# A change to a kernel

A Trainium2 kernel in Tile for eight cores. Each change is traced through the code before it is run; then its result is given, and at the end why.

## The inputs

From the reference program:

~~~python
kernel_name = 'mk_adaln_ffn_d2_seqx_r4_14c0d7'
~~~

The reference program's inputs, by name, type and shape, before any split over the cores:

~~~text
x: bfloat16 [8, 256, 256]
cond_8: bfloat16 [8, 8]
L0_cond_W_base: bfloat16 [256, 256]
L0_cond_b_base: bfloat16 [256]
L0_cond_As: bfloat16 [8, 16, 256]
L0_cond_Bs: bfloat16 [8, 256, 16]
L0_ffn_ln_g: bfloat16 [256]
L0_ffn_ln_b: bfloat16 [256]
L0_ffn_aw1: bfloat16 [256, 1024]
L0_ffn_ab1: bfloat16 [1024]
L0_ffn_aw2: bfloat16 [1024, 256]
L0_ffn_ab2: bfloat16 [256]
L0_ffn_gate_w: bfloat16 [256, 6]
L0_ffn_gate_b: bfloat16 [6]
L0_ffn_ew1: bfloat16 [6, 256, 512]
L0_ffn_eb1: bfloat16 [6, 512]
L0_ffn_ew2: bfloat16 [6, 512, 256]
L0_ffn_eb2: bfloat16 [6, 256]
L0_ffn_gens: bfloat16 [4, 256, 256]
L0_ffn_gc_w: bfloat16 [512, 1]
L0_ffn_gc_b: bfloat16 [1]
L1_cond_weight: bfloat16 [8, 256, 256]
L1_cond_mask: bfloat16 [256, 256]
L1_cond_bias: bfloat16 [256]
L1_ffn_router_w: bfloat16 [256, 14]
L1_ffn_rms_w: bfloat16 [14, 256]
L1_ffn_w1: bfloat16 [14, 256, 512]
L1_ffn_w2: bfloat16 [14, 512, 256]
L1_ffn_rms_w_s: bfloat16 [2, 256]
L1_ffn_w1_s: bfloat16 [2, 256, 512]
L1_ffn_w2_s: bfloat16 [2, 512, 256]
~~~

## The kernel

This version passes the check below. Parts that the changes do not touch are left out, as marked.

~~~python
import concourse.bass as bass
import concourse.tile as tile
from concourse import mybir
from concourse.masks import make_identity
from concourse.kernels.custom_comms.mesh import tile_mesh_allgather_device
F32 = mybir.dt.float32
BF = mybir.dt.bfloat16
AF = mybir.ActivationFunctionType
OP = mybir.AluOpType
GROUPS = [list(range(8))]
SQUARINGS = 5
def input_shard_spec():
    return {
        "x": (("core_a", "core_b", "hbm"), None, None),
        "cond_8": (("core_a", "core_b", "hbm"), None),
        "L0_ffn_gens": (("core_a", "core_b"), None, None),
    }
def kernel(tc, ins, outs):
    nc = tc.nc
    out = outs[0]
    ins = {k: v[:] for k, v in ins.items()}
    from contextlib import ExitStack
    with ExitStack() as ctx:
        cst = ctx.enter_context(tc.sbuf_pool(name="cst", bufs=1))
        wrk = ctx.enter_context(tc.sbuf_pool(name="wrk", bufs=2))
        psH = ctx.enter_context(tc.psum_pool(name="psH", bufs=5))
        psO = ctx.enter_context(tc.psum_pool(name="psO", bufs=3))
        psM = psO
        def ct(shape, dt, name):
            return cst.tile(shape, dt, name=name, tag=name)
        ident = ct([128, 128], BF, "ident")
# ... lines 32 to 34 left out
        vp = nc.vector.partition_id()
        vch = vp % 2
        vtr = (vp // 2 + 1) % 2
# ... lines 38 to 44 left out
        wb_sb = ct([128, 2, 256], BF, "wb_sb")
# ... lines 46 to 51 left out
        rowb = ct([128, 1280], BF, "rowb")
# ... lines 53 to 55 left out
        eb2p = ct([128, 256], BF, "eb2p")
        nc.vector.memset(eb2p[:], 0.0)
        sel0 = ct([128, 128], BF, "sel0")
# ... lines 59 to 68 left out
        gw = ct([128, 2, 6], BF, "gw")
# ... lines 70 to 80 left out
        lw = ct([128, 8, 2, 256], BF, "lw")
        msk = ct([128, 2, 256], BF, "msk")
# ... lines 83 to 100 left out
        DEPTH = 4
        hist = []
        for dst, src in big:
            i_ = nc.sync.dma_start(out=dst, in_=src)
            if len(hist) >= DEPTH:
                tc.add_manual_dep(i_.ins, hist[-DEPTH].ins.name, mybir.DependencyInfo(mybir.DependencyClass.Sync, mybir.DependencyReason.DATA), reason="pace")
# ... lines 107 to 116 left out
        nc.gpsimd.dma_start(out=rw[:], in_=ins["L1_ffn_router_w"].rearrange("(c p) e -> p c e", p=128))
        def mm(o, l, r, s, e):
            nc.tensor.matmul(o, lhsT=l, rhs=r, start=s, stop=e)
        def tps(dst, src):
            nc.tensor.transpose(dst, src, ident[:])
        def copy_v(dst, src):
            nc.vector.tensor_copy(dst, src)
        def copy_s(dst, src):
            nc.scalar.copy(dst, src)
        def transpose256(src, name):
            ps = psM.tile([128, 2, 256], BF, name=name, tag="o")
            for c in range(2):
                for m in range(2):
                    tps(ps[:, c, m * 128:(m + 1) * 128], src[:, m, c * 128:(c + 1) * 128])
            return ps
        sc = 2.0 ** -SQUARINGS
        def ew(name, tag=None, bufs=1):
            return cst.tile([128, 2, 2, 256], BF, name=name, tag=tag or name, bufs=bufs)
        def sst(o, a, s, b):
            nc.vector.scalar_tensor_tensor(out=o, in0=a, scalar=s, in1=b, op0=OP.mult, op1=OP.add)
        A = ew("A")
        A4 = ew("A4")
        iblk = ct([128, 2, 256], BF, "iblk")
        def expm_start():
            nc.vector.tensor_scalar(out=A[:, :, 0], in0=g_sb[:], scalar1=sc, scalar2=None, op0=OP.mult)
            ps = transpose256(g_sb, "ps_gT")
            nc.vector.tensor_scalar(out=A[:, :, 1], in0=ps[:], scalar1=sc, scalar2=None, op0=OP.mult)
            nc.vector.tensor_scalar(out=A4[:, :, 0, :], in0=A[:, :, 0, :], scalar1=4.0, scalar2=None, op0=OP.mult)
            nc.gpsimd.memset(iblk[:], 0.0)
            for m in range(2):
                nc.gpsimd.tensor_copy(iblk[:, m, m * 128:(m + 1) * 128], ident[:])
        def prod(X, Ys, name):
            p_ = [psH.tile([128, 256], F32, name=f"{name}{m}", tag="h") for m in range(2)]
            for m in range(2):
                for k in range(2):
                    for n, Y in enumerate(Ys):
                        mm(p_[m][:], X[:, k, 1, m * 128:(m + 1) * 128], Y[:, k, 0, :],
                           k == 0 and n == 0, k == 1 and n == len(Ys) - 1)
            return p_
        def twin(X, name):
            pt = psM.tile([128, 2, 256], BF, name=name, tag="o")
            for m in range(2):
                for c in range(2):
                    tps(pt[:, c, m * 128:(m + 1) * 128], X[:, m, 0, c * 128:(c + 1) * 128])
            for c in range(2):
                nc.scalar.copy(X[:, c, 1, :], pt[:, c, :])
        def expm():
            p_ = prod(A, [A], "ps_a2")
            a2 = ew("a2")
            for m in range(2):
                nc.vector.tensor_copy(a2[:, m, 0, :], p_[m][:])
            yield
            twin(a2, "ps_a2T")
            W = cst.tile([128, 2, 256], F32, name="W", tag="W")
            sst(W[:], a2[:, :, 0], 0.5, A[:, :, 0])
            yield
            p_ = prod(a2, [A4, a2], "ps_y")
            E = ew("E0", "xe", 2)
            for m in range(2):
                sst(E[:, m, 0, :], p_[m][:], 1.0 / 24, W[:, m, :])
            yield
            twin(E, "ps_ET")
            yield
            for s in range(SQUARINGS - 1):
                p_ = prod(E, [E], f"ps_s{s}")
                nE = ew(f"E{s + 1}", "xe", 2)
                for m in range(2):
                    sst(nE[:, m, 0, :], E[:, m, 0, :], 2.0, p_[m][:])
                yield
                twin(nE, f"ps_E{s}T")
                E = nE
                yield
            selL = ct([128, 2, 128], BF, "selL")
            selR = ct([128, 2, 256], BF, "selR")
            q_ = ct([128, 256], F32, "q_")
            nc.vector.tensor_copy(selL[:], E[:].rearrange("p k i (c f) -> p k (i c) f", f=128)[:, :, bass.ds((1 - vtr) * 2 + vch, 1), :].rearrange("p k a f -> p k (a f)"))
            nc.vector.tensor_copy(selR[:], E[:, :, bass.ds(vtr, 1), :].rearrange("p k a f -> p k (a f)"))
            sst(q_[:], E[:].rearrange("p k i f -> p (k i) f")[:, bass.ds(vch * 2 + vtr, 1), :].rearrange("p a f -> p (a f)"), 2.0,
                iblk[:, bass.ds(vch, 1), :].rearrange("p a f -> p (a f)"))
            yield
            pl_ = psH.tile([128, 256], F32, name="ps_last", tag="h")
            for k in range(2):
                mm(pl_[:], selL[:, k, :], selR[:, k, :], k == 0, k == 1)
            emine = ct([128, 256], BF, "emine")
            nc.vector.tensor_tensor(out=emine[:], in0=pl_[:], in1=q_[:], op=OP.add)
            tile_mesh_allgather_device(tc, eall[:], emine[:], "R p f -> S p R f", replica_groups=GROUPS)
            yield
        eall = ct([128, 8, 256], BF, "eall")
        xT = ct([128, 2, 256], BF, "xT")
        wbT = ct([128, 2, 256], BF, "wbT")
# ... lines 207 to 212 left out
        nhalf = ct([128, 1], F32, "nhalf")
        nc.vector.memset(nhalf[:], -0.5)
        def cond_ab():
            ps = psM.tile([128, 2, 128], BF, name="ps_as", tag="o")
            for c in range(2):
                tps(ps[:, c, :], as_sb[:, c * 128:(c + 1) * 128])
            copy_s(asT[:], ps[:])
            ps = psM.tile([128, 2, 128], BF, name="ps_bs", tag="o")
            for c in range(2):
                tps(ps[:, c, :], bs_sb[:, c].rearrange("p e r -> p (e r)"))
            nc.scalar.mul(wer2[:], wer[:], 2.0)
            copy_s(bsT[:], ps[:].rearrange("p a b -> p (a b)"))
        def cond_h():
            ps = psM.tile([128, 256], F32, name="ps_h", tag="o")
            for c in range(2):
                mm(ps[:], asT[:, c, :], xT[:, c, :], c == 0, c == 1)
            nc.scalar.mul(hT[:], ps[:], wer2[:])
        def small_a():
            ps = psM.tile([128, 128], BF, name="ps_rowsA", tag="o")
            tps(ps[:], rowsA[:])
            copy_v(cpk[:], ps[:, 0:16])
        st = [dict(), dict()]
        def l0_head(t):
            S = st[t]
            ts = slice(t * 128, (t + 1) * 128)
            py = psO.tile([128, 256], F32, name=f"py{t}", tag="o")
            for c in range(2):
                mm(py[:], xT[:, c, ts], wbT[:, c, :], c == 0, False)
            mm(py[:], hT[:, ts], bsT[:], False, False)
            mm(py[:], sel0[:], rowb[:, 0:256], False, True)
            yield
            bst = wrk.tile([128, 6], F32, name="bst", tag="bst")
            nc.vector.bn_stats(bst[:], py[:])
            mv = ct([128, 2], F32, f"mv{t}")
            nc.vector.bn_aggr(mv[:], bst[:])
            rstd = ct([128, 1], F32, f"rstd{t}")
            nc.vector.tensor_scalar(out=rstd[:], in0=mv[:, 1:2], scalar1=1e-5, scalar2=None, op0=OP.add)
            nc.gpsimd.tensor_tensor(out=rstd[:], in0=rstd[:], in1=nhalf[:], op=OP.pow)
            yield
            z = wrk.tile([128, 256], BF, name="z", tag="z")
            nc.vector.tensor_scalar(out=z[:], in0=py[:], scalar1=mv[:, 0:1], scalar2=rstd[:], op0=OP.subtract, op1=OP.mult)
            res = ct([128, 256], F32, f"res{t}")
            nc.vector.tensor_tensor(out=res[:], in0=py[:], in1=x_sb[:, t, :], op=OP.add)
            yield
            pz = psM.tile([128, 2, 128], BF, name=f"pz{t}", tag="o")
            xn = ct([128, 2, 128], BF, f"xn{t}")
            for c in range(2):
                tps(pz[:, c, :], z[:, c * 128:(c + 1) * 128])
            for c in range(2):
                nc.vector.tensor_scalar(out=xn[:, c, :], in0=pz[:, c, :], scalar1=cpk[:, c:c + 1], scalar2=cpk[:, 2 + c:3 + c], op0=OP.mult, op1=OP.add)
            S["xn"], S["res"], S["mv"], S["rstd"] = xn, res, mv, rstd
            yield
        vv = ct([128, 2, 12], BF, "vv")
        kk = ct([128, 3, 6], F32, "kk")
        def hilo(dst, src_f32, n):
            nc.vector.tensor_copy(dst[..., 0:n], src_f32)
            nc.vector.tensor_tensor(out=dst[..., n:2 * n], in0=src_f32, in1=dst[..., 0:n], op=OP.subtract)
        def router_consts():
            ggf = ct([128, 2, 6], F32, "ggf")
            for c in range(2):
                nc.vector.tensor_scalar(out=ggf[:, c, :], in0=gw[:, c, :], scalar1=cpk[:, c:c + 1], scalar2=None, op0=OP.mult)
            gg = ct([128, 2, 12], BF, "gg")
            hilo(gg, ggf[:], 6)
            bb = ct([128, 2, 3, 128], BF, "bb")
            for c in range(2):
                nc.gpsimd.tensor_copy(bb[:, c, 0, :], cpk[:, 12 + c:13 + c].to_broadcast([128, 128]))
                nc.gpsimd.memset(bb[:, c, 1, :], 1.0)
                nc.gpsimd.tensor_copy(bb[:, c, 2, :], cpk[:, 2 + c:3 + c].to_broadcast([128, 128]))
            yield
            ps = psM.tile([128, 12], F32, name="ps_u", tag="o")
            for c in range(2):
                mm(ps[:], bs_sb[:, c].rearrange("p e r -> p (e r)"), gg[:, c, :], c == 0, c == 1)
            uf = ct([128, 6], F32, "uf")
            copy_v(uf[:], ps[:, 0:6])
            nc.vector.tensor_tensor(out=uf[:], in0=uf[:], in1=ps[:, 6:12], op=OP.add)
            nc.vector.tensor_scalar(out=uf[:], in0=uf[:], scalar1=wer2[:], scalar2=None, op0=OP.mult)
            uu = ct([128, 12], BF, "uu")
            hilo(uu, uf[:], 6)
            yield
            vf = ct([128, 2, 6], F32, "vf")
            ps = psM.tile([128, 2, 12], F32, name="ps_v", tag="o")
            for k in range(2):
                for c in range(2):
                    mm(ps[:, k, :], wb_sb[:, c, k * 128:(k + 1) * 128], gg[:, c, :], c == 0, False)
                mm(ps[:, k, :], as_sb[:, k * 128:(k + 1) * 128], uu[:], False, True)
            copy_v(vf[:], ps[:, :, 0:6])
            nc.vector.tensor_tensor(out=vf[:], in0=vf[:], in1=ps[:, :, 6:12], op=OP.add)
            hilo(vv, vf[:], 6)
            yield
            ps = psM.tile([128, 3, 12], F32, name="ps_k", tag="o")
            for j in range(2):
                for c in range(2):
                    mm(ps[:, j, :], bb[:, c, j, :], gg[:, c, :], c == 0, c == 1)
            for c in range(2):
                mm(ps[:, 2, 0:6], bb[:, c, 2, :], gw[:, c, :], c == 0, False)
            mm(ps[:, 2, 0:6], sel0[:], rowb[:, 1024:1030], False, True)
            copy_v(kk[:], ps[:, :, 0:6])
            nc.vector.tensor_tensor(out=kk[:, 0:2, :], in0=kk[:, 0:2, :], in1=ps[:, 0:2, 6:12], op=OP.add)
            yield
        def l0_router(t):
            S = st[t]
            ts = slice(t * 128, (t + 1) * 128)
            mv, rstd = S["mv"], S["rstd"]
            pl = psM.tile([128, 12], F32, name=f"pl{t}", tag="o")
            for c in range(2):
                mm(pl[:], xT[:, c, ts], vv[:, c, :], c == 0, c == 1)
            lg = ct([128, 8], F32, f"lg{t}")
            nc.vector.memset(lg[:, 6:8], -1e30)
            tmp = wrk.tile([128, 6], F32, name="ltmp", tag="ltmp")
            nc.vector.tensor_tensor(out=tmp[:], in0=pl[:, 0:6], in1=kk[:, 0, :], op=OP.add)
            nc.vector.tensor_tensor(out=tmp[:], in0=tmp[:], in1=pl[:, 6:12], op=OP.add)
            tm2 = wrk.tile([128, 6], F32, name="ltm2", tag="ltm2")
            nc.vector.tensor_scalar(out=tm2[:], in0=kk[:, 1, :], scalar1=mv[:, 0:1], scalar2=None, op0=OP.mult)
            nc.vector.tensor_tensor(out=tmp[:], in0=tmp[:], in1=tm2[:], op=OP.subtract)
            nc.vector.scalar_tensor_tensor(out=lg[:, 0:6], in0=tmp[:], scalar=rstd[:], in1=kk[:, 2, :], op0=OP.mult, op1=OP.add)
            m8 = wrk.tile([128, 8], F32, name="m8", tag="m8")
            nc.vector.max(m8[:], lg[:])
            d = wrk.tile([128, 1], F32, name="d", tag="d")
            nc.vector.tensor_tensor(out=d[:], in0=m8[:, 0:1], in1=m8[:, 1:2], op=OP.subtract)
            th = wrk.tile([128, 1], F32, name="th", tag="th")
            nc.scalar.activation(th[:], d[:], AF.Tanh, scale=0.5)
            yield
            w2_ = wrk.tile([128, 1], F32, name="w2_", tag="w2_")
            nc.vector.tensor_scalar(out=w2_[:], in0=th[:], scalar1=-0.5, scalar2=0.5, op0=OP.mult, op1=OP.add)
            ge2 = wrk.tile([128, 6], F32, name="ge2", tag="ge2")
            nc.vector.tensor_scalar(out=ge2[:], in0=lg[:, 0:6], scalar1=m8[:, 1:2], scalar2=w2_[:], op0=OP.is_ge, op1=OP.mult)
            ge1 = wrk.tile([128, 6], F32, name="ge1", tag="ge1")
            nc.vector.tensor_scalar(out=ge1[:], in0=lg[:, 0:6], scalar1=m8[:, 0:1], scalar2=th[:], op0=OP.is_ge, op1=OP.mult)
            wf = ct([128, 6], F32, f"wf{t}")
            nc.vector.tensor_tensor(out=wf[:], in0=ge1[:], in1=ge2[:], op=OP.add)
            wp = ct([128, 128], BF, f"wp{t}")
            nc.gpsimd.memset(wp[:], 0.0)
            copy_v(wp[:, 0:6], wf[:])
            yield
            pwT = psM.tile([128, 128], BF, name=f"pwT{t}", tag="o")
            tps(pwT[:], wp[:])
            wT = ct([128, 128], BF, f"wT{t}")
            copy_v(wT[:], pwT[:])
            S["wf"], S["wT"] = wf, wT
            yield
        def gelu_chunks(hh, p_, cols, j0, n):
            for j in range(n):
                nc.scalar.activation(hh[:, j0 + j, :], p_[:, j, :], AF.Gelu, bias=cols[:, j:j + 1])
        def l0_ffn(t):
            S = st[t]
            xn = S["xn"]
            ah = wrk.tile([128, 8, 128], BF, name="ah", tag="ah")
            acc = ct([128, 256], F32, f"macc{t}")
            nb = ct([128, 256], BF, f"nb{t}")
            S["nb"] = nb
            hid = {}
            def first(u):
                p_ = psH.tile([128, 4, 128], F32, name=f"ph{t}{u}", tag="h")
                for j in range(4):
                    for c in range(2):
                        w = aw1[:, c, (u * 4 + j) * 128:(u * 4 + j + 1) * 128] if u < 2 else ew1[u - 2][:, c, j * 128:(j + 1) * 128]
                        mm(p_[:, j, :], w, xn[:, c, :], c == 0, c == 1)
                if u < 2:
                    gelu_chunks(ah, p_, cpk[:, 4 + u * 4:8 + u * 4], u * 4, 4)
                else:
                    hid[u] = wrk.tile([128, 4, 128], BF, name="hh", tag="hh", bufs=4)
                    gelu_chunks(hid[u], p_, cpb[:, (u - 2) * 4:(u - 2) * 4 + 4], 0, 4)
            def second(u):
                if u == 0:
                    S["pa"] = psO.tile([128, 256], F32, name=f"pa{t}", tag="o")
                if u < 2:
                    pa = S["pa"]
                    for j in range(4):
                        mm(pa[:], ah[:, u * 4 + j, :], aw2[:, u * 4 + j, :], u == 0 and j == 0, False)
                    if u == 1:
                        mm(pa[:], sel0[:], rowb[:, 768:1024], False, True)
                        ab = ct([128, 256], F32, f"ab{t}")
                        copy_v(ab[:], pa[:])
                        ra = ct([128, 256], F32, f"ra{t}")
                        nc.vector.tensor_tensor(out=ra[:], in0=pa[:], in1=S["res"][:], op=OP.add)
                        S["ab"], S["ra"] = ab, ra
                        pw = psO.tile([128, 256], F32, name=f"pm{t}", tag="o")
                        mm(pw[:], S["wT"][:], eb2p[:], True, True)
                        copy_v(acc[:], pw[:])
                    return
                e = u - 2
                po = psO.tile([128, 256], F32, name=f"pmo{t}{e}", tag="o")
                for j in range(4):
                    mm(po[:], hid[u][:, j, :], ew2[e][:, j, :], j == 0, j == 3)
                dst = nb if e == 5 else acc
                nc.vector.scalar_tensor_tensor(out=dst[:], in0=po[:], scalar=S["wf"][:, e:e + 1], in1=acc[:], op0=OP.mult, op1=OP.add)
            first(0)
            yield
            first(1)
            yield
            for u in range(8):
                if u + 2 < 8:
                    first(u + 2)
                    yield
                second(u)
                yield
        def small_b():
            ps = psM.tile([128, 128], BF, name="ps_rowsB", tag="o")
            tps(ps[:], rowsB[:])
            copy_v(cpb[:], ps[:, 0:56])
        cbf = ct([128, 8], F32, "cbf")
        gcbh = ct([128, 1], F32, "gcbh")
        gcB = ct([128, 2, 256], BF, "gcB")
        def gate_consts():
            nc.vector.tensor_scalar(out=gcbh[:], in0=gcb[:], scalar1=0.5, scalar2=None, op0=OP.mult)
            ps = psM.tile([128, 2, 256], F32, name="ps_gc", tag="o")
            mm(ps[:].rearrange("p a b -> p (a b)"), sel0[:], rowg[:], True, True)
            copy_s(gcB[:], ps[:])
        rr = ct([128, 2, 257], BF, "rr")
        def rotation():
            def pr(L, R, name):
                p_ = psH.tile([128, 2, 256], F32, name=name, tag="h")
                for m in range(2):
                    for k in range(2):
                        mm(p_[:, m, :], L(k)[:, m * 128:(m + 1) * 128], R(k), k == 0 and m == 0, k == 1 and m == 1)
                return p_
            r01T = ct([128, 2, 256], BF, "r01T")
            r23 = ct([128, 2, 256], BF, "r23")
            a_ = pr(lambda k: eall[:, 2 + k, :], lambda k: eall[:, k, :], "ps_r01")
            b_ = pr(lambda k: eall[:, 4 + k, :], lambda k: eall[:, 6 + k, :], "ps_r23")
            copy_s(r01T[:], a_[:])
            copy_v(r23[:], b_[:])
            yield
            c_ = pr(lambda k: r01T[:, k, :], lambda k: r23[:, k, :], "ps_r")
            copy_v(rr[:, :, 0:256], c_[:])
            rg = ct([128, 2], F32, "rg")
            junk = ct([128, 256], F32, "rgj")
            for k in range(2):
                nc.vector.tensor_tensor_reduce(out=junk[:], in0=c_[:, k, :], in1=gcB[:, 1, :], scale=1.0, scalar=0.0, op0=OP.mult, op1=OP.add, accum_out=rg[:, k:k + 1])
            copy_v(rr[:, :, 256:257], rg[:].unsqueeze(2))
            yield
        def gate_pre(t):
            S = st[t]
            la = ct([128, 1], F32, f"la{t}")
            junk = wrk.tile([128, 256], F32, name="laj", tag="laj")
            nc.vector.tensor_tensor_reduce(out=junk[:], in0=S["ab"][:], in1=gcB[:, 0, :], scale=0.5, scalar=gcbh[:], op0=OP.mult, op1=OP.add, accum_out=la[:])
            S["la"] = la
        def l0_tail(t):
            S = st[t]
            nb = S["nb"]
            pn = psM.tile([128, 2, 128], BF, name=f"pnT{t}", tag="o")
            for c in range(2):
                tps(pn[:, c, :], nb[:, c * 128:(c + 1) * 128])
            nT = ct([128, 2, 128], BF, f"nT{t}")
            copy_v(nT[:], pn[:])
            yield
            pd = psM.tile([128, 257], F32, name=f"pd{t}", tag="o")
            for c in range(2):
                mm(pd[:], nT[:, c, :], rr[:, c, :], c == 0, c == 1)
            th = wrk.tile([128, 1], F32, name="gth", tag="gth")
            nc.scalar.activation(th[:], pd[:, 256:257], AF.Tanh, bias=S["la"][:], scale=0.5)
            df = wrk.tile([128, 256], F32, name="df", tag="df")
            nc.vector.tensor_tensor(out=df[:], in0=pd[:, 0:256], in1=S["ab"][:], op=OP.subtract)
            yield
            g = wrk.tile([128, 1], F32, name="gg_", tag="gg_")
            nc.vector.tensor_scalar(out=g[:], in0=th[:], scalar1=0.5, scalar2=0.5, op0=OP.mult, op1=OP.add)
            x1b = wrk.tile([128, 256], BF, name="x1b", tag="x1b")
            nc.vector.scalar_tensor_tensor(out=x1b[:], in0=df[:], scalar=g[:], in1=S["ra"][:], op0=OP.mult, op1=OP.add)
            x1 = ct([128, 256], F32, f"x1{t}")
            nc.vector.scalar_tensor_tensor(out=x1[:], in0=df[:], scalar=g[:], in1=S["ra"][:], op0=OP.mult, op1=OP.add)
            yield
            px = psM.tile([128, 2, 128], BF, name=f"pxT{t}", tag="o")
            for c in range(2):
                tps(px[:, c, :], x1b[:, c * 128:(c + 1) * 128])
            x1T = ct([128, 2, 128], BF, f"x1T{t}")
            copy_v(x1T[:], px[:])
            S["x1"], S["x1T"] = x1, x1T
            yield
        wbt = ct([128, 2, 256], BF, "wbt")
        def l1_weights():
            copy_v(cbf[:], cb[:])
            acc = ct([128, 2, 256], F32, "wacc")
            nc.vector.tensor_scalar(out=acc[:], in0=lw[:, 0], scalar1=cbf[:, 0:1], scalar2=None, op0=OP.mult)
            for g in range(1, 8):
                yield
                nc.vector.scalar_tensor_tensor(out=acc[:], in0=lw[:, g], scalar=cbf[:, g:g + 1], in1=acc[:], op0=OP.mult, op1=OP.add)
            wbo = ct([128, 2, 256], BF, "wbo")
            nc.vector.tensor_tensor(out=wbo[:], in0=acc[:], in1=msk[:], op=OP.mult)
            yield
            copy_v(wbt[:], transpose256(wbo, "ps_wbt")[:])
            yield
        def scaled(t, e):
            k = 52 + e * 2 if e < 2 else 24 + (e - 2) * 2
            xs = wrk.tile([128, 2, 128], BF, name="xs", tag="xs", bufs=4)
            xh = st[t]["xh"]
            nc.vector.tensor_scalar(out=xs[:, 0, :], in0=xh[:, 0, :], scalar1=cpb[:, k:k + 1], scalar2=None, op0=OP.mult)
            nc.gpsimd.tensor_scalar(out=xs[:, 1, :], in0=xh[:, 1, :], scalar1=cpb[:, k + 1:k + 2], scalar2=None, op0=OP.mult)
            return xs
        def l1_head(t):
            S = st[t]
            py = psM.tile([128, 256], F32, name=f"py1{t}", tag="o")
            for c in range(2):
                mm(py[:], S["x1T"][:, c, :], wbt[:, c, :], c == 0, False)
            mm(py[:], sel0[:], rowb[:, 256:512], False, True)
            junk = wrk.tile([128, 256], BF, name="junk", tag="junk")
            ms = ct([128, 1], F32, f"ms{t}")
            nc.scalar.activation(junk[:], py[:], AF.Square, accum_out=ms[:])
            yield
            nc.vector.tensor_scalar(out=ms[:], in0=ms[:], scalar1=1.0 / 256, scalar2=1.1920929e-07, op0=OP.mult, op1=OP.add)
            rs = ct([128, 1], F32, f"rs{t}")
            nc.gpsimd.tensor_tensor(out=rs[:], in0=ms[:], in1=nhalf[:], op=OP.pow)
            yield
            yield
            z = wrk.tile([128, 256], BF, name="z1", tag="z")
            nc.vector.tensor_scalar(out=z[:], in0=py[:], scalar1=rs[:], scalar2=None, op0=OP.mult)
            yield
            pz = psM.tile([128, 2, 128], BF, name=f"pz1{t}", tag="o")
            for c in range(2):
                tps(pz[:, c, :], z[:, c * 128:(c + 1) * 128])
            xh = ct([128, 2, 128], BF, f"xh{t}")
            copy_v(xh[:], pz[:])
            S["xh"] = xh
            S["ms"], S["rs"] = ms, rs
            yield
        def l1_router(t):
            S = st[t]
            xh, ms, rs = S["xh"], S["ms"], S["rs"]
            pl = psM.tile([128, 14], F32, name=f"pl1{t}", tag="o")
            for c in range(2):
                mm(pl[:], xh[:, c, :], rw[:, c, :], c == 0, c == 1)
            sd = wrk.tile([128, 1], F32, name="sd", tag="sd")
# ... lines 534 to 536 left out
            m8 = wrk.tile([128, 8], F32, name="m81", tag="m8")
# ... lines 538 to 540 left out
            dd = wrk.tile([128, 15], F32, name="dd", tag="dd")
            nc.vector.tensor_scalar(out=dd[:], in0=lg[:, 0:15], scalar1=m8[:, 0:1], scalar2=-0.5, op0=OP.subtract, op1=OP.mult)
            u = wrk.tile([128, 15], F32, name="u", tag="u")
            nc.scalar.activation(u[:], dd[:], AF.Tanh)
            yield
            den = wrk.tile([128, 15], F32, name="den", tag="den")
            nc.vector.tensor_scalar(out=den[:], in0=u[:], scalar1=1.0, scalar2=None, op0=OP.add)
            nc.vector.reciprocal(den[:], den[:])
            num = wrk.tile([128, 15], F32, name="num", tag="num")
            nc.vector.tensor_scalar(out=num[:], in0=u[:], scalar1=-1.0, scalar2=1.0, op0=OP.mult, op1=OP.add)
            ex = wrk.tile([128, 15], F32, name="ex", tag="ex")
            nc.vector.tensor_tensor(out=ex[:], in0=num[:], in1=den[:], op=OP.mult)
            zs = wrk.tile([128, 1], F32, name="zs", tag="zs")
            nc.vector.reduce_sum(zs[:], ex[:, 0:14], axis=mybir.AxisListType.X)
            s1_ = wrk.tile([128, 1], F32, name="s1_", tag="s1_")
# ... lines 556 to 558 left out
            mk = wrk.tile([128, 14], F32, name="mk", tag="mk")
# ... lines 560 to 564 left out
        def l1_ffn(t):
            S = st[t]
            acc = ct([128, 256], F32, f"acc{t}")
            xs, hid = {}, {}
            def first(e):
                p_ = psH.tile([128, 4, 128], F32, name=f"p1h{t}{e}", tag="h")
                for j in range(4):
                    for c in range(2):
                        mm(p_[:, j, :], w1[e][:, c, j * 128:(j + 1) * 128], xs[e][:, c, :], c == 0, c == 1)
                hid[e] = wrk.tile([128, 4, 128], BF, name="h1", tag="hh", bufs=4)
                nc.scalar.activation(hid[e][:], p_[:], AF.Silu)
            def second(e):
                if e != 1:
                    S["po"] = psO.tile([128, 256], F32, name=f"po{t}{e}", tag="o")
                po = S["po"]
                for j in range(4):
                    mm(po[:], hid[e][:, j, :], w2[e][:, j, :], e != 1 and j == 0, e >= 1 and j == 3)
                if e == 1:
                    nc.vector.tensor_tensor(out=acc[:], in0=po[:], in1=S["x1"][:], op=OP.add)
                elif e >= 2:
                    S["fin"] = acc if e < 15 else ct([128, 256], BF, f"fin{t}")
                    nc.vector.scalar_tensor_tensor(out=S["fin"][:], in0=po[:], scalar=S["wt"][:, e - 2:e - 1], in1=acc[:], op0=OP.mult, op1=OP.add)
# ... lines 587 to 603 left out
            yield
        def seq(*gens):
            for g in gens:
                if isinstance(g, int):
                    for _ in range(g):
                        yield
                else:
                    yield from g
        def call(f, *a):
            f(*a)
            yield
        def lazy(f, *a):
            yield from f(*a)
        def step(*gens):
            for g in gens:
                next(g, None)
        def run(main, *sides):
            for _ in main:
                step(*sides)
        def drain(*gens):
            for g in gens:
                for _ in g:
                    pass
        def rowsT():
            small_a()
            yield
        with tc.manual_schedule(engines={mybir.EngineType.PE, mybir.EngineType.Activation, mybir.EngineType.DVE, mybir.EngineType.Pool}):
            expm_start()
            copy_s(xT[:], transpose256(x_sb, "ps_xT")[:])
            copy_s(wbT[:], transpose256(wb_sb, "ps_wbT")[:])
            X = expm()
            H0, H1 = l0_head(0), l0_head(1)
            cond_ab()
            step(X)
            cond_h()
            step(X)
            step(H0)
            small_a()
            step(H0, X, H1, H0, H1, X, H0, X, H1, H0, X, H1)
            RC = seq(lazy(router_consts), lazy(l0_router, 0), lazy(l0_router, 1))
            step(RC, X, RC, H1, X)
            small_b()
            side = seq(call(gate_consts), 6, call(gate_pre, 0))
            LW = seq(9, l1_weights())
            run(l0_ffn(0), X, RC, side, LW)
# ... lines 649 to 658 left out
~~~

## The check

Each version is built for the chip and then run in the instruction-level simulator with its race detector on. The run must end, and the outputs must be finite and agree with the reference within bounds. A version can fail by a data race, a semaphore race, a deadlock, NaN or inf, wrong values, a read of memory that it has not written, or a refusal by the build. The simulator fills memory that was never written with NaN and refuses most reads of bytes that still belong to an earlier tile. Tile gives a tile its slot at its first write; tiles of one tag take their slots in the order in which the code first writes them, while other ready work may be reordered; a deadlock over slots is found when the kernel is built.

## Change 1, to the kernel above

~~~diff
--- before.py
+++ after.py
@@ -23,8 +23,8 @@
     with ExitStack() as ctx:
         cst = ctx.enter_context(tc.sbuf_pool(name="cst", bufs=1))
         wrk = ctx.enter_context(tc.sbuf_pool(name="wrk", bufs=2))
-        psH = ctx.enter_context(tc.psum_pool(name="psH", bufs=5))
-        psO = ctx.enter_context(tc.psum_pool(name="psO", bufs=3))
+        psH = ctx.enter_context(tc.psum_pool(name="psH", bufs=4))
+        psO = ctx.enter_context(tc.psum_pool(name="psO", bufs=4))
         psM = psO
         def ct(shape, dt, name):
             return cst.tile(shape, dt, name=name, tag=name)
@@ -32,9 +32,6 @@
         make_identity(nc, ident[:])
         warm = ct([128, 1], F32, "warm")
         nc.vector.memset(warm[:], 0.0)
-        vp = nc.vector.partition_id()
-        vch = vp % 2
-        vtr = (vp // 2 + 1) % 2
         wer = ct([128, 1], BF, "wer")
         nc.gpsimd.dma_start(out=wer[:], in_=ins["cond_8"][0].unsqueeze(1).to_broadcast([8, 16]).unsqueeze(2))
         r2 = lambda ap: ap.rearrange("(c p) -> c p", p=128)
@@ -137,21 +134,25 @@
         A = ew("A")
         A4 = ew("A4")
         iblk = ct([128, 2, 256], BF, "iblk")
+        idn = {k: ct([128, 128], BF, f"id{k}") for k in (2, 12, 24)}
+        core = {}
         def expm_start():
             nc.vector.tensor_scalar(out=A[:, :, 0], in0=g_sb[:], scalar1=sc, scalar2=None, op0=OP.mult)
             ps = transpose256(g_sb, "ps_gT")
             nc.vector.tensor_scalar(out=A[:, :, 1], in0=ps[:], scalar1=sc, scalar2=None, op0=OP.mult)
             nc.vector.tensor_scalar(out=A4[:, :, 0, :], in0=A[:, :, 0, :], scalar1=4.0, scalar2=None, op0=OP.mult)
+            for k in (12, 24, 2):
+                nc.gpsimd.tensor_scalar(out=idn[k][:], in0=ident[:], scalar1=float(k), scalar2=None, op0=OP.mult)
             nc.gpsimd.memset(iblk[:], 0.0)
             for m in range(2):
                 nc.gpsimd.tensor_copy(iblk[:, m, m * 128:(m + 1) * 128], ident[:])
-        def prod(X, Ys, name):
+        def prod(X, Ys, name, adds=(), adds1=()):
             p_ = [psH.tile([128, 256], F32, name=f"{name}{m}", tag="h") for m in range(2)]
             for m in range(2):
-                for k in range(2):
-                    for n, Y in enumerate(Ys):
-                        mm(p_[m][:], X[:, k, 1, m * 128:(m + 1) * 128], Y[:, k, 0, :],
-                           k == 0 and n == 0, k == 1 and n == len(Ys) - 1)
+                ops = [(X[:, k, 1, m * 128:(m + 1) * 128], Y[:, k, 0, :]) for k in range(2) for Y in Ys]
+                ops += [(w[:], Z[:, m, 0, :]) for w, Z in tuple(adds) + (tuple(adds1) if m else ())]
+                for n, (l, r) in enumerate(ops):
+                    mm(p_[m][:], l, r, n == 0, n == len(ops) - 1)
             return p_
         def twin(X, name):
             pt = psM.tile([128, 2, 256], BF, name=name, tag="o")
@@ -163,29 +164,28 @@
         def expm():
             p_ = prod(A, [A], "ps_a2")
             a2 = ew("a2")
-            for m in range(2):
-                nc.vector.tensor_copy(a2[:, m, 0, :], p_[m][:])
+            copy_v(a2[:, 0, 0, :], p_[0][:])
+            copy_s(a2[:, 1, 0, :], p_[1][:])
             yield
             twin(a2, "ps_a2T")
-            W = cst.tile([128, 2, 256], F32, name="W", tag="W")
-            sst(W[:], a2[:, :, 0], 0.5, A[:, :, 0])
-            yield
-            p_ = prod(a2, [A4, a2], "ps_y")
+            yield
+            p_ = prod(a2, [A4, a2], "ps_y", adds=((idn[24], A), (idn[12], a2)))
             E = ew("E0", "xe", 2)
-            for m in range(2):
-                sst(E[:, m, 0, :], p_[m][:], 1.0 / 24, W[:, m, :])
+            nc.vector.tensor_scalar(out=E[:, 0, 0, :], in0=p_[0][:], scalar1=1.0 / 24, scalar2=None, op0=OP.mult)
+            nc.scalar.mul(E[:, 1, 0, :], p_[1][:], 1.0 / 24)
             yield
             twin(E, "ps_ET")
             yield
             for s in range(SQUARINGS - 1):
-                p_ = prod(E, [E], f"ps_s{s}")
+                p_ = prod(E, [E], f"ps_s{s}", adds1=((idn[2], E),))
                 nE = ew(f"E{s + 1}", "xe", 2)
-                for m in range(2):
-                    sst(nE[:, m, 0, :], E[:, m, 0, :], 2.0, p_[m][:])
+                sst(nE[:, 0, 0, :], E[:, 0, 0, :], 2.0, p_[0][:])
+                copy_s(nE[:, 1, 0, :], p_[1][:])
                 yield
                 twin(nE, f"ps_E{s}T")
                 E = nE
                 yield
+            vch, vtr = core["ch"], core["tr"]
             selL = ct([128, 2, 128], BF, "selL")
             selR = ct([128, 2, 256], BF, "selR")
             q_ = ct([128, 256], F32, "q_")
@@ -212,11 +212,12 @@
         cpb = ct([128, 56], F32, "cpb")
         nhalf = ct([128, 1], F32, "nhalf")
         nc.vector.memset(nhalf[:], -0.5)
-        def cond_ab():
+        def cond_a():
             ps = psM.tile([128, 2, 128], BF, name="ps_as", tag="o")
             for c in range(2):
                 tps(ps[:, c, :], as_sb[:, c * 128:(c + 1) * 128])
             copy_s(asT[:], ps[:])
+        def cond_b():
             ps = psM.tile([128, 2, 128], BF, name="ps_bs", tag="o")
             for c in range(2):
                 tps(ps[:, c, :], bs_sb[:, c].rearrange("p e r -> p (e r)"))
@@ -232,6 +233,8 @@
             tps(ps[:], rowsA[:])
             copy_v(cpk[:], ps[:, 0:16])
         st = [dict(), dict()]
+        mv2 = ct([128, 2, 2], F32, "mv2")
+        rstd2 = ct([128, 2], F32, "rstd2")
         def l0_head(t):
             S = st[t]
             ts = slice(t * 128, (t + 1) * 128)
@@ -243,14 +246,15 @@
             yield
             bst = wrk.tile([128, 6], F32, name="bst", tag="bst")
             nc.vector.bn_stats(bst[:], py[:])
-            mv = ct([128, 2], F32, f"mv{t}")
-            nc.vector.bn_aggr(mv[:], bst[:])
-            rstd = ct([128, 1], F32, f"rstd{t}")
-            nc.vector.tensor_scalar(out=rstd[:], in0=mv[:, 1:2], scalar1=1e-5, scalar2=None, op0=OP.add)
-            nc.gpsimd.tensor_tensor(out=rstd[:], in0=rstd[:], in1=nhalf[:], op=OP.pow)
+            mv = mv2[:, t, :]
+            nc.vector.bn_aggr(mv, bst[:])
+            rstd = rstd2[:, t:t + 1]
+            S["mv"] = mv
+            nc.vector.tensor_scalar(out=rstd, in0=mv[:, 1:2], scalar1=1e-5, scalar2=None, op0=OP.add)
+            nc.gpsimd.tensor_tensor(out=rstd, in0=rstd, in1=nhalf[:], op=OP.pow)
             yield
             z = wrk.tile([128, 256], BF, name="z", tag="z")
-            nc.vector.tensor_scalar(out=z[:], in0=py[:], scalar1=mv[:, 0:1], scalar2=rstd[:], op0=OP.subtract, op1=OP.mult)
+            nc.vector.tensor_scalar(out=z[:], in0=py[:], scalar1=mv[:, 0:1], scalar2=rstd, op0=OP.subtract, op1=OP.mult)
             res = ct([128, 256], F32, f"res{t}")
             nc.vector.tensor_tensor(out=res[:], in0=py[:], in1=x_sb[:, t, :], op=OP.add)
             yield
@@ -260,24 +264,25 @@
                 tps(pz[:, c, :], z[:, c * 128:(c + 1) * 128])
             for c in range(2):
                 nc.vector.tensor_scalar(out=xn[:, c, :], in0=pz[:, c, :], scalar1=cpk[:, c:c + 1], scalar2=cpk[:, 2 + c:3 + c], op0=OP.mult, op1=OP.add)
-            S["xn"], S["res"], S["mv"], S["rstd"] = xn, res, mv, rstd
+            S["xn"], S["res"] = xn, res
             yield
         vv = ct([128, 2, 12], BF, "vv")
         kk = ct([128, 3, 6], F32, "kk")
         def hilo(dst, src_f32, n):
             nc.vector.tensor_copy(dst[..., 0:n], src_f32)
             nc.vector.tensor_tensor(out=dst[..., n:2 * n], in0=src_f32, in1=dst[..., 0:n], op=OP.subtract)
-        def router_consts():
+        def routers():
             ggf = ct([128, 2, 6], F32, "ggf")
             for c in range(2):
                 nc.vector.tensor_scalar(out=ggf[:, c, :], in0=gw[:, c, :], scalar1=cpk[:, c:c + 1], scalar2=None, op0=OP.mult)
-            gg = ct([128, 2, 12], BF, "gg")
-            hilo(gg, ggf[:], 6)
             bb = ct([128, 2, 3, 128], BF, "bb")
             for c in range(2):
                 nc.gpsimd.tensor_copy(bb[:, c, 0, :], cpk[:, 12 + c:13 + c].to_broadcast([128, 128]))
                 nc.gpsimd.memset(bb[:, c, 1, :], 1.0)
                 nc.gpsimd.tensor_copy(bb[:, c, 2, :], cpk[:, 2 + c:3 + c].to_broadcast([128, 128]))
+            yield
+            gg = ct([128, 2, 12], BF, "gg")
+            hilo(gg, ggf[:], 6)
             yield
             ps = psM.tile([128, 12], F32, name="ps_u", tag="o")
             for c in range(2):
@@ -285,9 +290,19 @@
             uf = ct([128, 6], F32, "uf")
             copy_v(uf[:], ps[:, 0:6])
             nc.vector.tensor_tensor(out=uf[:], in0=uf[:], in1=ps[:, 6:12], op=OP.add)
+            yield
+            ps = psM.tile([128, 3, 12], F32, name="ps_k", tag="o")
+            for j in range(2):
+                for c in range(2):
+                    mm(ps[:, j, :], bb[:, c, j, :], gg[:, c, :], c == 0, c == 1)
+            for c in range(2):
+                mm(ps[:, 2, 0:6], bb[:, c, 2, :], gw[:, c, :], c == 0, False)
+            mm(ps[:, 2, 0:6], sel0[:], rowb[:, 1024:1030], False, True)
             nc.vector.tensor_scalar(out=uf[:], in0=uf[:], scalar1=wer2[:], scalar2=None, op0=OP.mult)
+            copy_v(kk[:], ps[:, :, 0:6])
             uu = ct([128, 12], BF, "uu")
             hilo(uu, uf[:], 6)
+            nc.vector.tensor_tensor(out=kk[:, 0:2, :], in0=kk[:, 0:2, :], in1=ps[:, 0:2, 6:12], op=OP.add)
             yield
             vf = ct([128, 2, 6], F32, "vf")
             ps = psM.tile([128, 2, 12], F32, name="ps_v", tag="o")
@@ -295,60 +310,71 @@
                 for c in range(2):
                     mm(ps[:, k, :], wb_sb[:, c, k * 128:(k + 1) * 128], gg[:, c, :], c == 0, False)
                 mm(ps[:, k, :], as_sb[:, k * 128:(k + 1) * 128], uu[:], False, True)
+            yield
             copy_v(vf[:], ps[:, :, 0:6])
             nc.vector.tensor_tensor(out=vf[:], in0=vf[:], in1=ps[:, :, 6:12], op=OP.add)
+            yield
             hilo(vv, vf[:], 6)
             yield
-            ps = psM.tile([128, 3, 12], F32, name="ps_k", tag="o")
-            for j in range(2):
+            while "mv" not in st[1]:
+                yield
+            mv, rstd = mv2, rstd2
+            pl = psM.tile([128, 2, 12], F32, name="pl", tag="o")
+            for t in range(2):
                 for c in range(2):
-                    mm(ps[:, j, :], bb[:, c, j, :], gg[:, c, :], c == 0, c == 1)
-            for c in range(2):
-                mm(ps[:, 2, 0:6], bb[:, c, 2, :], gw[:, c, :], c == 0, False)
-            mm(ps[:, 2, 0:6], sel0[:], rowb[:, 1024:1030], False, True)
-            copy_v(kk[:], ps[:, :, 0:6])
-            nc.vector.tensor_tensor(out=kk[:, 0:2, :], in0=kk[:, 0:2, :], in1=ps[:, 0:2, 6:12], op=OP.add)
-            yield
-        def l0_router(t):
-            S = st[t]
-            ts = slice(t * 128, (t + 1) * 128)
-            mv, rstd = S["mv"], S["rstd"]
-            pl = psM.tile([128, 12], F32, name=f"pl{t}", tag="o")
-            for c in range(2):
-                mm(pl[:], xT[:, c, ts], vv[:, c, :], c == 0, c == 1)
-            lg = ct([128, 8], F32, f"lg{t}")
-            nc.vector.memset(lg[:, 6:8], -1e30)
-            tmp = wrk.tile([128, 6], F32, name="ltmp", tag="ltmp")
-            nc.vector.tensor_tensor(out=tmp[:], in0=pl[:, 0:6], in1=kk[:, 0, :], op=OP.add)
-            nc.vector.tensor_tensor(out=tmp[:], in0=tmp[:], in1=pl[:, 6:12], op=OP.add)
-            tm2 = wrk.tile([128, 6], F32, name="ltm2", tag="ltm2")
-            nc.vector.tensor_scalar(out=tm2[:], in0=kk[:, 1, :], scalar1=mv[:, 0:1], scalar2=None, op0=OP.mult)
-            nc.vector.tensor_tensor(out=tmp[:], in0=tmp[:], in1=tm2[:], op=OP.subtract)
-            nc.vector.scalar_tensor_tensor(out=lg[:, 0:6], in0=tmp[:], scalar=rstd[:], in1=kk[:, 2, :], op0=OP.mult, op1=OP.add)
-            m8 = wrk.tile([128, 8], F32, name="m8", tag="m8")
-            nc.vector.max(m8[:], lg[:])
-            d = wrk.tile([128, 1], F32, name="d", tag="d")
-            nc.vector.tensor_tensor(out=d[:], in0=m8[:, 0:1], in1=m8[:, 1:2], op=OP.subtract)
-            th = wrk.tile([128, 1], F32, name="th", tag="th")
+                    mm(pl[:, t, :], xT[:, c, t * 128:(t + 1) * 128], vv[:, c, :], c == 0, c == 1)
+            bc = lambda ap: ap.unsqueeze(2).to_broadcast([128, 2, 6])
+            kb = lambda j: kk[:, j:j + 1, :].to_broadcast([128, 2, 6])
+            def tt(o, a, b_, op):
+                nc.vector.tensor_tensor(out=o, in0=a, in1=b_, op=op)
+            tm2 = ct([128, 2, 6], F32, "ltm2")
+            tt(tm2[:], kb(1), bc(mv[:, :, 0]), OP.mult)
+            lg = ct([128, 2, 8], F32, "lg0")
+            nc.vector.memset(lg[:, :, 6:8], -1e30)
+            tt(tm2[:], kb(0), tm2[:], OP.subtract)
+            yield
+            tmp = ct([128, 2, 6], F32, "ltmp")
+            tt(tmp[:], pl[:, :, 0:6], tm2[:], OP.add)
+            tt(tmp[:], tmp[:], pl[:, :, 6:12], OP.add)
+            yield
+            tt(tmp[:], tmp[:], bc(rstd[:]), OP.mult)
+            tt(lg[:, :, 0:6], tmp[:], kb(2), OP.add)
+            yield
+            m8 = ct([128, 2, 8], F32, "m8")
+            for t in range(2):
+                nc.vector.max(m8[:, t, :], lg[:, t, :])
+            yield
+            d = ct([128, 2], F32, "d")
+            tt(d[:], m8[:, :, 0], m8[:, :, 1], OP.subtract)
+            th = ct([128, 2], F32, "th")
             nc.scalar.activation(th[:], d[:], AF.Tanh, scale=0.5)
-            yield
-            w2_ = wrk.tile([128, 1], F32, name="w2_", tag="w2_")
+            ge1 = ct([128, 2, 6], F32, "ge1")
+            ge2 = ct([128, 2, 6], F32, "ge2")
+            tt(ge1[:], lg[:, :, 0:6], bc(m8[:, :, 0]), OP.is_ge)
+            tt(ge2[:], lg[:, :, 0:6], bc(m8[:, :, 1]), OP.is_ge)
+            yield
+            w2_ = ct([128, 2], F32, "w2_")
             nc.vector.tensor_scalar(out=w2_[:], in0=th[:], scalar1=-0.5, scalar2=0.5, op0=OP.mult, op1=OP.add)
-            ge2 = wrk.tile([128, 6], F32, name="ge2", tag="ge2")
-            nc.vector.tensor_scalar(out=ge2[:], in0=lg[:, 0:6], scalar1=m8[:, 1:2], scalar2=w2_[:], op0=OP.is_ge, op1=OP.mult)
-            ge1 = wrk.tile([128, 6], F32, name="ge1", tag="ge1")
-            nc.vector.tensor_scalar(out=ge1[:], in0=lg[:, 0:6], scalar1=m8[:, 0:1], scalar2=th[:], op0=OP.is_ge, op1=OP.mult)
-            wf = ct([128, 6], F32, f"wf{t}")
-            nc.vector.tensor_tensor(out=wf[:], in0=ge1[:], in1=ge2[:], op=OP.add)
-            wp = ct([128, 128], BF, f"wp{t}")
+            tt(ge1[:], ge1[:], bc(th[:]), OP.mult)
+            yield
+            wf = ct([128, 2, 6], F32, "wf")
+            tt(ge2[:], ge2[:], bc(w2_[:]), OP.mult)
+            tt(wf[:], ge1[:], ge2[:], OP.add)
+            for t in range(2):
+                st[t]["wf"] = wf[:, t, :]
+            wp = ct([128, 2, 128], BF, "wp")
             nc.gpsimd.memset(wp[:], 0.0)
-            copy_v(wp[:, 0:6], wf[:])
-            yield
-            pwT = psM.tile([128, 128], BF, name=f"pwT{t}", tag="o")
-            tps(pwT[:], wp[:])
-            wT = ct([128, 128], BF, f"wT{t}")
+            yield
+            copy_v(wp[:, :, 0:6], wf[:])
+            yield
+            yield
+            pwT = psM.tile([128, 2, 128], BF, name="pwT", tag="o")
+            for t in range(2):
+                tps(pwT[:, t, :], wp[:, t, :])
+            wT = ct([128, 2, 128], BF, "wT")
             copy_v(wT[:], pwT[:])
-            S["wf"], S["wT"] = wf, wT
+            for t in range(2):
+                st[t]["wT"] = wT[:, t, :]
             yield
         def gelu_chunks(hh, p_, cols, j0, n):
             for j in range(n):
@@ -384,18 +410,22 @@
                         ab = ct([128, 256], F32, f"ab{t}")
                         copy_v(ab[:], pa[:])
                         ra = ct([128, 256], F32, f"ra{t}")
-                        nc.vector.tensor_tensor(out=ra[:], in0=pa[:], in1=S["res"][:], op=OP.add)
+                        nc.gpsimd.tensor_tensor(out=ra[:], in0=ab[:], in1=S["res"][:], op=OP.add)
                         S["ab"], S["ra"] = ab, ra
-                        pw = psO.tile([128, 256], F32, name=f"pm{t}", tag="o")
-                        mm(pw[:], S["wT"][:], eb2p[:], True, True)
-                        copy_v(acc[:], pw[:])
                     return
                 e = u - 2
                 po = psO.tile([128, 256], F32, name=f"pmo{t}{e}", tag="o")
                 for j in range(4):
                     mm(po[:], hid[u][:, j, :], ew2[e][:, j, :], j == 0, j == 3)
                 dst = nb if e == 5 else acc
-                nc.vector.scalar_tensor_tensor(out=dst[:], in0=po[:], scalar=S["wf"][:, e:e + 1], in1=acc[:], op0=OP.mult, op1=OP.add)
+                if e == 0:
+                    nc.vector.tensor_scalar(out=acc[:], in0=po[:], scalar1=S["wf"][:, 0:1], scalar2=None, op0=OP.mult)
+                else:
+                    nc.vector.scalar_tensor_tensor(out=dst[:], in0=po[:], scalar=S["wf"][:, e:e + 1], in1=acc[:], op0=OP.mult, op1=OP.add)
+                if e == 3:
+                    pw = psO.tile([128, 256], F32, name=f"pm{t}", tag="o")
+                    mm(pw[:], S["wT"], eb2p[:], True, True)
+                    nc.vector.tensor_tensor(out=acc[:], in0=pw[:], in1=acc[:], op=OP.add)
             first(0)
             yield
             first(1)
@@ -434,11 +464,12 @@
             copy_v(r23[:], b_[:])
             yield
             c_ = pr(lambda k: r01T[:, k, :], lambda k: r23[:, k, :], "ps_r")
-            copy_v(rr[:, :, 0:256], c_[:])
+            copy_s(rr[:, :, 0:256], c_[:])
+            yield
             rg = ct([128, 2], F32, "rg")
             junk = ct([128, 256], F32, "rgj")
             for k in range(2):
-                nc.vector.tensor_tensor_reduce(out=junk[:], in0=c_[:, k, :], in1=gcB[:, 1, :], scale=1.0, scalar=0.0, op0=OP.mult, op1=OP.add, accum_out=rg[:, k:k + 1])
+                nc.vector.tensor_tensor_reduce(out=junk[:], in0=rr[:, k, 0:256], in1=gcB[:, 1, :], scale=1.0, scalar=0.0, op0=OP.mult, op1=OP.add, accum_out=rg[:, k:k + 1])
             copy_v(rr[:, :, 256:257], rg[:].unsqueeze(2))
             yield
         def gate_pre(t):
@@ -469,7 +500,8 @@
             x1b = wrk.tile([128, 256], BF, name="x1b", tag="x1b")
             nc.vector.scalar_tensor_tensor(out=x1b[:], in0=df[:], scalar=g[:], in1=S["ra"][:], op0=OP.mult, op1=OP.add)
             x1 = ct([128, 256], F32, f"x1{t}")
-            nc.vector.scalar_tensor_tensor(out=x1[:], in0=df[:], scalar=g[:], in1=S["ra"][:], op0=OP.mult, op1=OP.add)
+            nc.gpsimd.tensor_scalar(out=x1[:], in0=df[:], scalar1=g[:], scalar2=None, op0=OP.mult)
+            S["x1t"] = x1
             yield
             px = psM.tile([128, 2, 128], BF, name=f"pxT{t}", tag="o")
             for c in range(2):
@@ -481,15 +513,23 @@
         wbt = ct([128, 2, 256], BF, "wbt")
         def l1_weights():
             copy_v(cbf[:], cb[:])
-            acc = ct([128, 2, 256], F32, "wacc")
-            nc.vector.tensor_scalar(out=acc[:], in0=lw[:, 0], scalar1=cbf[:, 0:1], scalar2=None, op0=OP.mult)
-            for g in range(1, 8):
+            acc = [ct([128, 2, 256], F32, f"wacc{i}") for i in range(2)]
+            tmpw = ct([128, 2, 256], F32, "tmpw")
+            nc.gpsimd.tensor_scalar(out=acc[0][:], in0=lw[:, 0], scalar1=cbf[:, 0:1], scalar2=None, op0=OP.mult)
+            for g in range(1, 3):
+                nc.gpsimd.tensor_scalar(out=tmpw[:], in0=lw[:, g], scalar1=cbf[:, g:g + 1], scalar2=None, op0=OP.mult)
+                nc.gpsimd.tensor_tensor(out=acc[0][:], in0=acc[0][:], in1=tmpw[:], op=OP.add)
+            nc.vector.tensor_scalar(out=acc[1][:], in0=lw[:, 3], scalar1=cbf[:, 3:4], scalar2=None, op0=OP.mult)
+            for g in range(4, 8):
                 yield
-                nc.vector.scalar_tensor_tensor(out=acc[:], in0=lw[:, g], scalar=cbf[:, g:g + 1], in1=acc[:], op0=OP.mult, op1=OP.add)
+                nc.vector.scalar_tensor_tensor(out=acc[1][:], in0=lw[:, g], scalar=cbf[:, g:g + 1], in1=acc[1][:], op0=OP.mult, op1=OP.add)
+            yield
+            nc.vector.tensor_tensor(out=acc[1][:], in0=acc[1][:], in1=acc[0][:], op=OP.add)
+            yield
             wbo = ct([128, 2, 256], BF, "wbo")
-            nc.vector.tensor_tensor(out=wbo[:], in0=acc[:], in1=msk[:], op=OP.mult)
-            yield
-            copy_v(wbt[:], transpose256(wbo, "ps_wbt")[:])
+            nc.vector.tensor_tensor(out=wbo[:], in0=acc[1][:], in1=msk[:], op=OP.mult)
+            yield
+            copy_s(wbt[:], transpose256(wbo, "ps_wbt")[:])
             yield
         def scaled(t, e):
             k = 52 + e * 2 if e < 2 else 24 + (e - 2) * 2
@@ -513,6 +553,7 @@
             nc.gpsimd.tensor_tensor(out=rs[:], in0=ms[:], in1=nhalf[:], op=OP.pow)
             yield
             yield
+            nc.gpsimd.tensor_tensor(out=S["x1"][:], in0=S["x1"][:], in1=S["ra"][:], op=OP.add)
             z = wrk.tile([128, 256], BF, name="z1", tag="z")
             nc.vector.tensor_scalar(out=z[:], in0=py[:], scalar1=rs[:], scalar2=None, op0=OP.mult)
             yield
@@ -628,24 +669,34 @@
             small_a()
             yield
         with tc.manual_schedule(engines={mybir.EngineType.PE, mybir.EngineType.Activation, mybir.EngineType.DVE, mybir.EngineType.Pool}):
+            vp = nc.vector.partition_id()
+            core["ch"] = vp % 2
+            core["tr"] = (vp // 2 + 1) % 2
+            wz = ct([128, 512], BF, "wz")
+            nc.vector.memset(wz[:], 0.0)
+            pz_ = psO.tile([128, 512], F32, name="ps_warm", tag="o")
+            for _ in range(4):
+                mm(pz_[:], wz[:, 0:128], wz[:], True, True)
             expm_start()
             copy_s(xT[:], transpose256(x_sb, "ps_xT")[:])
-            copy_s(wbT[:], transpose256(wb_sb, "ps_wbT")[:])
             X = expm()
             H0, H1 = l0_head(0), l0_head(1)
-            cond_ab()
+            RC = routers()
+            cond_a()
             step(X)
+            copy_s(wbT[:], transpose256(wb_sb, "ps_wbT")[:])
+            cond_b()
             cond_h()
-            step(X)
-            step(H0)
+            step(X, H0, X, H0, H1)
             small_a()
-            step(H0, X, H1, H0, H1, X, H0, X, H1, H0, X, H1)
-            RC = seq(lazy(router_consts), lazy(l0_router, 0), lazy(l0_router, 1))
-            step(RC, X, RC, H1, X)
-            small_b()
+            step(X, RC, H1, X, RC, H0, RC, X, H0, RC, H1, RC, X)
+            F = l0_ffn(0)
             side = seq(call(gate_consts), 6, call(gate_pre, 0))
             LW = seq(9, l1_weights())
-            run(l0_ffn(0), X, RC, side, LW)
+            step(F, H1, RC)
+            small_b()
+            step(F)
+            run(F, X, RC, RC, side, LW)
             drain(X, RC, side)
             T0 = seq(1, rotation(), l0_tail(0), l1_head(0))
             side = seq(6, call(gate_pre, 1))
~~~

### Trace

1. Inventory, in diff order.
 - Pools: `psH` 5 to 4 banks, `psO` 3 to 4.
 - The `partition_id` lines move into `manual_schedule`, handed over through `core`.
 - `idn` holds 2I, 12I and 24I in bf16; `prod` gains `adds` and `adds1`; `W` disappears; evacuations are split between DVE and ACT.
 - `cond_ab` is split in two.
 - Statistics become `mv2` and `rstd2`.
 - The routers merge into `routers`, with batched tiles `pl`, `lg0`, `m8`, `wf`, `wp`, `wT`.
 - `l0_ffn`: `ra` moves to Pool; the expert bias `pm` moves from u=1 to e=3.
 - `rotation`: copy on ACT, one more yield, gate row taken from `rr`.
 - `x1` is built in two Pool operations, in `l0_tail` and `l1_head`.
 - `l1_weights` is split between Pool and DVE.
 - A warm-up tile is added, and the call order changes.

2. Banks. 4 + 4 = 8 banks of 2 KiB. `ps_warm` is 512 × 4 = 2048 bytes, exactly one bank. `wz` is memset before the four matmuls read it. All four use start True on the same region, and PE completes matmuls in order, so the unread tile is harmless.

3. Does `expm` keep its algebra? The `ps_y` sum is a2(4A + a2) + 24A + 12a2. Divided by 24 it gives A + a2/2 + A³/6 + A⁴/24, which is what `W` plus the old product gave. The added operand `Z[:, m, 0, :]` under a scaled identity contributes row block m, which is the output block. For squarings, m=0 has no addition in PSUM and gets `sst(..., 2.0, ...)`; m=1 gets `idn[2]` in PSUM and a plain copy. Both give E² + 2E. With k in (0,1), `ps_y` has 4 + 2 = 6 operations, start at n=0 and stop at n=5; a squaring has 2 for m=0 and 3 for m=1. The constants 2, 12 and 24 are exact in bf16, and Pool writes them from SBUF `ident`. The algebra holds.

4. Is `core` filled before use? `X = expm()` runs no body. `core["ch"]` is set at the top of the block, and the read comes after the last squaring. The users of `vch` and `vtr` are the later `selL`, `selR` and `q_`. Whether a left-out line also uses the old names cannot be seen.

5. Slots of tag "o", the largest risk. The order is 0 `ps_warm`, 1 `ps_gT`, 2 `ps_xT`, 3 `ps_as`, 4 `ps_wbT`, 5 `ps_bs`, 6 `ps_h`, 7 `ps_a2T`, 8 `py0`, 9 `py1`, 10 `ps_rowsA`, 11 `ps_ET`. Next, H0's third step reads `py0` for `z` and `res`, freeing it, and then 12 is `ps_u`, 13 is `ps_E0T`, 14 is `pz0` and 15 is `ps_k`. `py1` is freed only at H1's third step, after 15. Could 13 wait for `py1`? A strict ring of four would map 13 onto 9, PE would stall, `pz0` behind it would not come, and DVE could not reach H1's `z`. Slots, however, are allocated from a free pool, so 13 can take any released bank. When 13 is written, 10 and 11 have their readers (`copy_v(cpk...)`, the twin copies) earlier in engine order, so banks become free while `py1` keeps one. No cycle follows.

6. Later "o" holds. RC's fifth step writes `ps_v` and the sixth reads it; between them lies `pz1`. In the first `run` trip `pl` and `ps_gc` appear; in trip 2 F opens `pa`, then RC's additions free `pl`. `pa` lives to trip 4 (`copy_v(ab[:], pa[:])`), with only a twin between. At most three are held together, so four banks suffice.

7. Tag "h". `prod` takes two tiles and releases both in its own step; `ph` is released by the Gelu reads in its step; `rotation` takes two, and `c_` is now fully read by one ACT copy. Four slots are enough.

8. Router order. RC runs five steps, one beside F, then two per trip. In trip 1 `hilo(vv...)` precedes `pl`; `"mv"` is already in `st[1]`, because H1's second step has run, so the while loop ends. Trip 2: logits. Trip 3: `m8`, `d`, `th`. Trip 4: `w2_`, `wf`. Trip 5: `wp`. Trip 6: `wT`. In trip 6 F runs first and `second(2)` reads `S["wf"]`, set in trip 4. `second(5)`, in trip 12, reads `S["wT"]`. Every Python key and every byte has an earlier writer.

9. Router values. tm2 = k0 − k1·mean, plus both halves of `pl`, times rstd, plus k2: the old formula. The weights become th·[≥max] + w2·[≥second], also the old ones. The two groups in `pl` share a bank and each opens with start; group t=0 is complete before t=1 clears the written bits, and the Trainium skill's PSUM page says that such a clear leaves data alone. `ps_v` and `ps_k` also close each group first. `ps[:, 2, 6:12]` is never read.

10. `l0_ffn`. `acc` is first written at e=0 as po·wf, replacing the bias seed; the bias is added at e=3, before e=5 writes `nb`. The sum is unchanged. `wT[:, t, :]` is [128,128], and the rows of `eb2p` start as zeros. `ra` on Pool reads `ab` and `res`, both SBUF; the skill bars Pool from PSUM, and the change reads `ab` in place of `pa`.

11. `x1`. Pool writes df·g in `l0_tail`, `S["x1"]` is set in its last step, and `l1_head` adds `ra` before the residual use at expert 1. `x1b` already has the whole sum for the matmul. `S["x1t"]` has no printed reader. T0 now takes 1 + 3 + 4 + 5 = 13 steps against 16 of `l0_ffn(1)`; the driver after it is left out, but the former 12 grew by only one.

12. `l1_weights`. Pool covers g = 0..2, DVE 3..7: all eight terms, then the join, the mask and the transpose. Yields go from 9 to 8, so `wbt` is written no later than before. Tile orders the Pool and DVE accesses to `acc[0]`.

13. `rotation`. `rr[:, k, 0:256]` is written by ACT before DVE reads it and before column 256 is filled. The gate sum now sees bf16 values, a rounding the main product already has; accumulation stays fp32.

14. Start order. `wbT` precedes H0; `cond_b` writes `wer2` before `cond_h`; `small_a` precedes RC and `pz0`; `small_b` precedes u=2, the first reader of `cpb`. `gate_pre(0)` falls in trip 8, after `ab` in trip 4.

15. Weighing. No step produced a fault. The riskiest access is `ps_E0T` being written while `py1` is held; release from a free pool, with banks 10 and 11 already read, closes it. What remains open is SBUF growth of a few KiB, whose total cannot be formed, and the left-out lines. The forecast is a pass.

Verdict before the run: it passes the check (chance of passing: 80 in 100).

### Result

The version passed the check.

## Why change 1 passed

A near version read memory that it had not written, or went out of bounds:

~~~text
concourse.bass_interp.WorkerFailure: Worker process crashed during simulation: 1 (exit code 1), 2 (exit code 1), 3 (exit code 1), 4 (exit code 1), 5 (exit code 1), 6 (exit code 1), 7 (exit code 1), 8 (exit code 1)
Worker 1 raised RuntimeError: Attempt to read data for sbuf tensor cpb_276 (id: 86) accessed memory that's uninitialized
(The other workers' errors are in this exception's `raised`, and on stderr.)
~~~

From that version to this one:

~~~diff
--- before.py
+++ after.py
@@ -692,7 +692,9 @@
             step(X, RC, H1, X, RC, H0, RC, X, H0, RC, H1, RC, X)
             F = l0_ffn(0)
-            side = seq(call(small_b), call(gate_consts), 6, call(gate_pre, 0))
+            side = seq(call(gate_consts), 6, call(gate_pre, 0))
             LW = seq(9, l1_weights())
-            step(F, H1, RC, F)
+            step(F, H1, RC)
+            small_b()
+            step(F)
             run(F, X, RC, RC, side, LW)
             drain(X, RC, side)
~~~

The change could most easily have broken at the first read of `cpb`. In the printed lines that tile is written only by `copy_v(cpb[:], ps[:, 0:56])` inside `small_b`. Its first printed reader is the `else` arm of `first(u)`: `gelu_chunks(hid[u], p_, cpb[:, ...], 0, 4)`, reached at u=2.

`l0_ffn(0)` issues `first(0)` on its first step, `first(1)` on its second and `first(2)` on its third. In the passing version `step(F, H1, RC)`, `small_b()` and `step(F)` come before `run(F, X, RC, RC, side, LW)`. The write is therefore traced before the third step, which is the first trip of `run`.

The near version had `step(F, H1, RC, F)`, which spends the first two steps, and left `call(small_b)` at the head of `side`. `run` advances its main generator before `step(*sides)`, so trip 1 issued `first(2)` before `side` called `small_b`. The message names `cpb_276` as uninitialized. It does not name the instruction, but that Gelu bias read is the only printed read of `cpb` traced before `small_b` there: the other reader, `scaled`, needs `xh` from `l1_head`, which comes later.

The deciding rule is Tile's: accesses to a tile are ordered as they are traced, so a write traced later cannot feed an earlier read, and the simulator refuses the read.

On a chip. No chip run of this version is shown, and a pass in the simulator leaves that open.

The trace in hindsight. The forecast was right. Step 14 decided it: "`small_b` precedes u=2, the first reader of `cpb`". Recounting gives trip 1 of `run` for u=2.

Step 4 is false in "the read comes after the last squaring". `range(SQUARINGS - 1)` makes four of five squarings; `vch` and `vtr` are read after the fourth, and `ps_last` is the fifth. Its conclusion about `core` stands.

Step 15 ranked `ps_E0T` as the riskiest access, while the near version failed at `cpb`. The tile order 0 to 15, trips 4, 6, 8 and 12, and the counts 13 and 8 recompute as stated. Step 12 is nevertheless false in "so `wbt` is written no later than before": the first `run` now advances `LW` 14 times instead of 16, so `wbt` is written on the third `LW` step after it, where it used to be the second.

The result settles, for the checker, the doubts about slots, SBUF space and left-out uses of `vch` and `vtr`. Steps 4, 11 and 15 flagged left-out lines.

To carry over. When a call that fills a constant tile moves between generators advanced in turn, count the main generator's steps to that tile's first reader, and remember whether the driver advances the main one before the sides. The filling call must be reached before that step.
